# A change to a kernel

A Trainium2 kernel in raw Bass. Each change is traced through the code before it is run; then its result is given, and at the end why.

## The inputs

From the reference program:

~~~python
kernel_name = 'mk_vit_tower_d4_tok_img1024_r4_1d1927'
~~~

The reference program's inputs, by name, type and shape:

~~~text
x: float32 [16, 3, 96, 96]
L0_tok_cls_token: float32 [1, 1, 256]
L0_tok_cls_pos_embedding: float32 [1, 1, 256]
L0_tok_ln1_g: float32 [768]
L0_tok_ln1_b: float32 [768]
L0_tok_W: float32 [768, 256]
L0_tok_bias: float32 [256]
L0_tok_ln2_g: float32 [256]
L0_tok_ln2_b: float32 [256]
L0_attn_Wq: float32 [256, 256]
L0_attn_bq: float32 [256]
L0_attn_Wk: float32 [256, 256]
L0_attn_bk: float32 [256]
L0_attn_Wv: float32 [256, 256]
L0_attn_bv: float32 [256]
L0_attn_Wo: float32 [256, 256]
L0_attn_bo: float32 [256]
L0_attn_Weq: float32 [256, 256]
L0_attn_beq: float32 [256]
L0_attn_Wek: float32 [256, 256]
L0_attn_bek: float32 [256]
L0_attn_amp_w: float32 [16, 256]
L0_attn_amp_b: float32 [16]
L0_attn_ph_w: float32 [16, 256]
L0_attn_ph_b: float32 [16]
L0_attn_mix_w: float32 [16, 16, 16]
L0_attn_mix_b: float32 [16, 16]
L0_attn_ln_g: float32 [256]
L0_attn_ln_b: float32 [256]
L0_ffn_router_weight: float32 [16, 256]
L0_ffn_router_bias: float32 [16]
L0_ffn_gate_up_proj: float32 [16, 256, 512]
L0_ffn_gate_up_bias: float32 [16, 512]
L0_ffn_down_proj: float32 [16, 256, 256]
L0_ffn_down_bias: float32 [16, 256]
L1_attn_wq: float32 [2, 256, 128]
L1_attn_wk: float32 [2, 256, 128]
L1_attn_wv: float32 [2, 256, 128]
L1_attn_wo: float32 [2, 128, 256]
L1_ffn_Wr: float32 [256, 8]
L1_ffn_W1: float32 [8, 256, 352]
L1_ffn_W2: float32 [8, 256, 352]
L1_ffn_W3: float32 [8, 352, 256]
L2_attn_Wq: float32 [256, 256]
L2_attn_bq: float32 [256]
L2_attn_Wk: float32 [256, 256]
L2_attn_bk: float32 [256]
L2_attn_Wv: float32 [256, 256]
L2_attn_bv: float32 [256]
L2_attn_Wo: float32 [256, 256]
L2_attn_bo: float32 [256]
L2_ffn_w_ln1: float32 [256]
L2_ffn_w_ln2: float32 [256]
L2_ffn_W_kvd: float32 [256, 64]
L2_ffn_W_qd: float32 [256, 64]
L2_ffn_W_ku: float32 [64, 128]
L2_ffn_W_qu: float32 [64, 128]
L2_ffn_W_vu: float32 [64, 256]
L2_ffn_W_ropeq: float32 [64, 128]
L2_ffn_W_ropek: float32 [256, 128]
L2_ffn_W_o: float32 [256, 256]
L2_ffn_Wg_s: float32 [256, 256]
L2_ffn_Wu_s: float32 [256, 256]
L2_ffn_Wd_s: float32 [256, 256]
L2_ffn_Wg_r: float32 [7, 256, 256]
L2_ffn_Wu_r: float32 [7, 256, 256]
L2_ffn_Wd_r: float32 [7, 256, 256]
L2_ffn_W_router: float32 [256, 7]
L2_ffn_routing_bias: float32 [7]
L3_attn_in_proj_weight: float32 [768, 256]
L3_attn_in_proj_bias: float32 [768]
L3_attn_out_proj_weight: float32 [256, 256]
L3_attn_out_proj_bias: float32 [256]
L3_ffn_router_w: float32 [8, 256]
L3_ffn_w1: float32 [8, 256, 1024]
L3_ffn_w2: float32 [8, 1024, 256]
~~~

## The kernel

This version passes the check below. Parts that the changes do not touch are left out, as marked.

~~~python
from contextlib import ExitStack
import numpy as np
import concourse.bass as bass
from concourse import mybir
F32 = mybir.dt.float32
F32R = mybir.dt.float32r
U32 = mybir.dt.uint32
ALU = mybir.AluOpType
ACT = mybir.ActivationFunctionType
AX = mybir.AxisListType
P = 128
IMAGES, SEQ, D = 16, 37, 256
GRID, PATCH, CHANNELS = 6, 16, 3
PATCH_DIM = CHANNELS * PATCH * PATCH
TOKENS = IMAGES * SEQ
TILES = -(-TOKENS // P)
PADDED = TILES * P
LAST = TOKENS - (TILES - 1) * P
HALF = TOKENS // 2
Q_COLS = PADDED + 64
KT = D // P
PK = PATCH_DIM // P
HEADS, HD = 16, 16
HPT = P // HD
EPS = 1e-5
REP = 3
BLOCKS = -(-HEADS // REP)
PAIR = 64 + SEQ
L0_E, L0_TOP, L0_ALPHA, L0_LIMIT = 16, 4, 1.702, 7.0
L0_BIASES = 4
L1_E, L1_HID, L1_PAD = 8, 352, 384
L2_E = 8
L3_E, L3_FF, L3_TOP = 8, 1024, 2
CHUNK = TOKENS * L3_TOP // L3_E
HCH = CHUNK // 2
L3_GROUPS = -(-SEQ // 4)
def offsets(parts):
    at, out = 0, {}
# ... lines 39 to 53 left out
WEIGHT_AT, FIRST_COLS = offsets(WEIGHTS["tok"] + WEIGHTS["l0"])
# ... lines 55 to 59 left out
WEIGHT_ROOM = FIRST_COLS + max(offsets(WEIGHTS[layer])[1] for layer in ("l1", "l3"))
COL_AT, COL_COLS = offsets([
    ("ln1_g", PK), ("ln1_b", PK), ("l0_bq", 2), ("l0_bk", 2), ("l0_beq", 2), ("l0_bek", 2), ("l0_bv", 2),
    ("l2_bq", 2), ("l2_bk", 2), ("w_ln1", 2), ("w_ln2", 2), ("l3_bq", 2), ("l3_bk", 2)])
ROW_AT, ROW_COLS = offsets([
# ... lines 65 to 67 left out
CONST_AT, CONST_COLS = offsets([
    ("ident", P), ("half", 2), ("minus_half", 2), ("ones", P), ("before", P), ("headmask", HPT), ("headmask4", 4), ("vmask37", HEADS), ("vmask16", HEADS),
# ... lines 70 to 76 stand in the diff
def constants():
    f = np.float32
# ... lines 79 to 116 left out
    rows = np.zeros((PADDED, D), f)
# ... lines 118 to 127 left out
    c["within"] = np.tile(np.arange(CHUNK, dtype=f)[None], (P, 1))
    c["chunk_at"] = np.tile(np.arange(L3_E, dtype=f)[None] * CHUNK, (P, 1))
    numbers = np.ones((P, TILES, 2), f)
# ... lines 131 to 137 stand in the diff
        c[f"upto{e}"] = np.tile((np.arange(e)[None] <= np.arange(e)[:, None]).astype(f).reshape(1, -1), (P, 1))
    for e in (16, 8, 7):
# ... lines 140 to 145 left out
def ordered(eng, sem, start=0):
    count = [0]
    def signal(ins):
        ins.then_inc(sem, 1)
        count[0] += 1
    def wait():
        eng.wait_ge(sem, start + count[0])
    def link(ins):
        signal(ins)
        wait()
    return link, signal, wait, count
def spread(ap, pattern, shape, **sizes):
    return ap.rearrange(pattern, **sizes).broadcast_to(shape)
def pipeline(eng, total, late, step, first=None):
# ... lines 160 to 169 left out
def build(nc, a, out):
    with ExitStack() as ctx:
        names = set()
        retired = []
        def sb(name, shape, dt=F32, where=ctx):
            return where.enter_context(nc.sbuf_tensor(name, shape, dt))
        def sem(name, where=None):
            assert name not in names
            names.add(name)
            if where is None:
                return ctx.enter_context(nc.semaphore(name))
            retired.append(nc.alloc_semaphore(name))
            return retired[-1]
# ... lines 183 to 186 left out
        ps = ctx.enter_context(nc.psum_tensor("ps", [P, 8, 512], F32))
        w_sb = sb("w_sb", [P, WEIGHT_ROOM])
# ... lines 189 to 197 left out
        def weight(name, k=KT):
            at, width = WEIGHT_AT[name]
            return w_sb[:, at:at + width].rearrange("p (k n) -> p k n", k=k)
# ... lines 201 to 206 left out
        def const(name):
            at, width = CONST_AT[name]
            return const_sb[:, at:at + width]
        ident = const("ident")
# ... lines 211 to 215 left out
        GROUPS = ((0, 2), (2, 4), (4, TILES))
        def group_stats(dve, link, signal, wait, bufs, src, tiles, s_var, rms=False, parts=1):
# ... lines 218 to 238 left out
        def norm_parts(src, dst, rms=False, scale=None):
# ... lines 240 to 291 left out
        def normalise(src, dst, rms=False, scale=None):
# ... lines 293 to 306 left out
        def load(sp, layer):
            parts = WEIGHTS[layer]
# ... lines 309 to 315 stand in the diff
        def fetch(sp, name, width, e, u):
            sp.dma_start(expert_w[:, u, 0:width], a[name][bass.ds(e, 1), :, :].rearrange("e p n -> p (e n)"))\
                .then_inc(s_w[u], 16)
        def tokens():
            with ExitStack() as st:
# ... lines 321 to 324 left out
                s_pat = [sem(f"tok_pat{t}") for t in range(TILES)]
# ... lines 326 to 481 left out
        def by_image(sp, v_rep, copies, s_vrep, parts):
            src = v_dram[0:TOKENS, :].rearrange("(b j) d -> j b d", j=SEQ)
            for part, (b0, b1) in enumerate(parts):
                for q in range(copies):
                    for j0, j1 in ((0, WIDE), (WIDE, SEQ)):
                        sp.dma_start(v_rep[q * SEQ + j0:q * SEQ + j1, b0:b1, :], src[j0:j1, b0:b1, :])\
                            .then_inc(s_vrep[part], 16)
# ... lines 489 to 504 left out
        def attend(tag, placed, later, ctx_fm, q_fm, k_fm, eq_fm=None, ek_fm=None, mask=None, mask_op=None, scale=1.0):
# ... lines 506 to 509 left out
            FULL = BLOCKS * REP * SEQ
# ... lines 511 to 670 left out
        def project(tag, layer, jobs, v_terms, v_bias=None, v_tm=None, pads=(), between=None, prepare=None, then=None, split=None,
# ... lines 672 to 676 left out
            RING = 4
# ... lines 678 to 1272 left out
                sem(f"{tag}_r{n}", st) for n in ("mm", "chain", "raw", "exp", "fronts", "gates"))
# ... lines 1274 to 1371 left out
        def first_split(tag, mt, where, clipped=False):
            up = 2 * KT * mt * P
            up_hi, up_lo = (sb(f"{tag}_up0_{n}", [P, up], F32R, where=where) for n in ("hi", "lo"))
            bias_sb = sb(f"{tag}_bias_sb", [P, 2, L0_BIASES], where=where) if clipped else None
            s_whi, s_wlo, s_bias = (sem(f"{tag}_{n}", where) for n in ("whi", "wlo", "bias"))
            ready = (1 + fetched[0]) * 16
            def high(act):
                act.wait_ge(s_w[0], ready)
                act.activation(up_hi[:, :], expert_w[:, 0, 0:up], ACT.Copy).then_inc(s_whi, 1)
                if clipped:
                    at = up + mt * D
                    act.activation(bias_sb[:, 0, :], expert_w[:, 0, at:at + L0_BIASES], ACT.Copy).then_inc(s_bias, 1)
            def low(pool):
                pool.wait_ge(s_whi, 1)
                pool.tensor_tensor(up_lo[:, :], expert_w[:, 0, 0:up], up_hi[:, :].bitcast(F32), ALU.subtract)\
                    .then_inc(s_wlo, 1)
            return up_hi, up_lo, bias_sb, s_whi, s_wlo, s_bias, high, low
        def experts(tag, w_in, E, mt, gates, routing, split, clipped=False, down_b=None, residual=None, shared=None,
                    following=None):
# ... lines 1391 to 1682 left out
        def tiled_experts(tag, w_in, E, top, widths, router, bias=None, clipped=False, down_b=None, following=None):
            NT = (TOKENS * top + E * (P - 1)) // P
            RING, ROWS, YS = 4, 4, 3
            MT, H = len(widths), sum(widths)
            down_at = 2 * KT * H
            width = down_at + MT * D
# ... lines 1689 to 1694 stand in the diff
            y_rows = nc.dram_tensor(f"{tag}_y_scratch", [NT * P + top * PADDED, D], F32).ap()
# ... lines 1696 to 1701 stand in the diff
                picked = sb(f"{tag}_picked", [P, top, TILES, E], where=st)
# ... lines 1703 to 1717 stand in the diff
                spare = sb(f"{tag}_spare", [P, NT], where=st)
                to_row = sb(f"{tag}_to_row", [P, NT], where=st)
                rows_u = sb(f"{tag}_rows_u", [P, NT, 2], U32, where=st)
                share = sb(f"{tag}_share", [P, top, TILES], where=st)
# ... lines 1722 to 1725 left out
                hid = sb(f"{tag}_hid", [P, 2, MT * P], where=st)
                y_tm = sb(f"{tag}_y_tm", [P, YS, D], where=st)
                back = sb(f"{tag}_back", [P, top, TILES, D], where=st)
                up_sb = sb(f"{tag}_up_sb", [P, 2, MT * P], where=st) if clipped else None
                gate_fm = sb(f"{tag}_gate_fm", [E, PADDED], where=st) if down_b is not None else None
                gates = sb(f"{tag}_gates", [P, TILES, E], where=st) if down_b is not None else None
                if many:
                    fronts = [sb(f"{tag}_front{i}", [P, TILES, 2 * E], where=st) for i in range(3)]
# ... lines 1734 to 1746 stand in the diff
                s_x = [sem(f"{tag}_x{u}", st) for u in range(ROWS)]
                s_y = [sem(f"{tag}_y{u}", st) for u in range(YS)]
                s_back = [sem(f"{tag}_back{t}", st) for t in range(TILES)]
# ... lines 1750 to 1755 stand in the diff
                        sp.dma_start(x_dram.rearrange("(t p) d -> p t d", p=P), xn[:, :, :]).then_inc(s_xd, 16)
                        sp.wait_ge(s_expert, 1)
# ... lines 1758 to 1772 stand in the diff
                                fetch(sp, name, next_width, u, u)
                    @block.gpsimd
                    def _(pool):
                        pool.memset(chosen[:, TILES, :].bitcast(F32), 0.0).then_inc(s_zero, 1)
# ... lines 1777 to 1785 stand in the diff
                        slots_4 = spread(const("slot_no")[:, 0:top], "p (i a o) -> p i a o", [P, top, TILES, NT],
# ... lines 1787 to 1789 left out
                        for c, what in enumerate((tokens_4, slots_4)):
                            pool.tensor_tensor(marks_5[:, :, :, c, :], in_4, what, ALU.mult).then_inc(s_marks, 1)
# ... lines 1792 to 1811 left out
                    def _(pe):
# ... lines 1813 to 1816 left out
                        mm.then_inc(s_mm, 1)
                        pe.wait_ge(s_tables, 2)
                        pe.wait_ge(s_zero, 1)
                        pe.wait_ge(s_chosen, 1)
# ... lines 1821 to 1825 left out
                                           start=False, stop=(j == TILES))
# ... lines 1827 to 1847 stand in the diff
                                pe.wait_ge(s_xfm, n - 1)
# ... lines 1849 to 1851 left out
                            mm.then_inc(s_xt, 1)
                        turn(0)
                        for n in range(NT + 1):
                            if n < NT:
                                pe.wait_ge(s_ring[n % RING], 16 * (n // RING + 1))
                                pe.wait_ge(s_xfm, n + 1)
                                for which, s_made in ((0, s_gate), (1, s_up)):
                                    if n >= 1:
                                        if clipped:
                                            pe.wait_ge(s_upb if which else s_least, MT * n)
                                        else:
                                            pe.wait_ge(s_hid if which else s_silu, NP * n)
# ... lines 1864 to 1868 left out
                                                           start=(k == 0), stop=(k == KT - 1))
# ... lines 1870 to 1880 stand in the diff
                                    c = down_at + m * D
                                    mm = pe.matmul(ps[:, 4 + e % 2, 0:D], hid[0:widths[m], e % 2, m * P:(m + 1) * P],
# ... lines 1883 to 1895 stand in the diff
                            if n >= 2:
# ... lines 1897 to 1906 stand in the diff
                                act.wait_ge(s_least, MT * (n + 1))
                                act.activation(gate_sb[:, n % 2, :], gate_sb[:, n % 2, :], ACT.Silu, scale=L0_ALPHA)\
                                    .then_inc(s_silu, 1)
                                act.wait_ge(s_up, n + 1)
                                if n >= 2:
                                    act.wait_ge(s_hid, n - 1)
# ... lines 1913 to 1916 left out
                            if n < NT and not clipped:
                                act.wait_ge(s_gate, n + 1)
                                if n >= 2:
                                    act.wait_ge(s_hid, NP * (n - 1))
                                for rows, c0, c1 in parts:
                                    act.activation(gate_sb[0:rows, n % 2, c0:c1], ps[0:rows, 0, c0:c1], ACT.Silu)\
# ... lines 1923 to 1934 stand in the diff
                        link, signal, wait, _ = ordered(dve, s_chain)
                        red3 = spread(red[:, :], "p (t o) -> p t o", [P, TILES, E], o=1)
                        score = lg[:, :, :]
                        signal(dve.tensor_scalar(spare[:, :], const("spare")[:, 0:NT], float(PADDED - NT * P), None,
                                                 ALU.add))
                        dve.wait_ge(s_mm, 1)
                        logits = ps[:, 7, 0:TILES * E].rearrange("p (t e) -> p t e", t=TILES)
                        if bias is None:
                            link(dve.tensor_copy(score, logits))
# ... lines 1944 to 1956 stand in the diff
                            link(dve.scalar_tensor_tensor(out=chosen[:, 0:TILES, :], in0=rank[:, :, :], scalar=float(top),
                                                          in1=valid, op0=ALU.is_lt, op1=ALU.mult))
                            dve.sem_inc(s_chosen, 1)
                            for i in range(top):
                                signal(dve.tensor_scalar(pick[:, i, :, :], rank[:, :, :], float(i), None, ALU.is_equal))
                            wait()
# ... lines 1963 to 1969 left out
                        def by_limit():
# ... lines 1971 to 1983 left out
                            link(dve.scalar_tensor_tensor(out=equal, in0=so_far, scalar=float(top), in1=equal,
                                                          op0=ALU.is_le, op1=ALU.mult))
# ... lines 1986 to 1993 stand in the diff
                                                   spread(const("slot_no")[:, 0:top], "p (i a o) -> p i a o", wide,
                                                          a=1, o=1), ALU.is_equal))
# ... lines 1996 to 2002 left out
                        dve.wait_ge(s_cnt, 1)
# ... lines 2004 to 2006 left out
                                               spread(const("tile_from")[:, 0:TILES], "p (a j) -> p a j",
                                                      [P, E, TILES], a=1), ALU.is_gt))
                        link(dve.tensor_reduce(count[:, :], over[:, :, :], AX.X, ALU.add))
# ... lines 2010 to 2020 stand in the diff
                        dve.tensor_scalar(tile_e[:, :], number[:, :], float(E - 1), None, ALU.min).then_inc(s_expert, 1)
                        link(dve.tensor_tensor(picked[:, :, :, :], pick[:, :, :, :],
                                               spread(at_e[:, :, :], "p (a t) e -> p a t e", [P, top, TILES, E], a=1),
# ... lines 2024 to 2040 stand in the diff
                        link(dve.tensor_copy(sums[:, :, :], sums_ps))
                        signal(dve.scalar_tensor_tensor(out=to_row[:, :], in0=sums[:, 1, :], scalar=0.0,
                                                        in1=spare[:, :], op0=ALU.is_equal, op1=ALU.mult))
                        link(dve.scalar_tensor_tensor(out=sums[:, 0, :], in0=sums[:, 1, :], scalar=float(PADDED),
# ... lines 2045 to 2062 stand in the diff
                                if n >= 2:
                                    dve.wait_ge(s_hid, n - 1)
# ... lines 2065 to 2073 left out
                                dve.wait_ge(s_silu, n + 1)
                                if n >= 2:
                                    dve.wait_ge(s_down, n - 1)
# ... lines 2077 to 2082 stand in the diff
                            if n >= 2:
                                dve.wait_ge(s_down, n - 1)
# ... lines 2085 to 2100 stand in the diff
            RING, ROWS = 4, 4
            base = list(fetched)
            width = KT * L3_FF + L3_FF // P * D
            MT = L3_FF // P
            with ExitStack() as st:
                lg = sb("l3_lg", [P, TILES, E], where=st)
                cnt = sb("l3_cnt", [P, TILES, E], where=st)
                pick = sb("l3_pick", [P, 2, TILES, E], where=st)
# ... lines 2109 to 2131 left out
                    sem(f"l3r_{n}", st) for n in ("mm", "chain", "m", "cnt", "e", "idx", "xd", "no", "hits", "sums",
                                                  "rows"))
# ... lines 2134 to 2137 left out
                    sem(f"l3c_{n}", st) for n in ("xt", "xfm", "up", "hid", "down", "yfm", "yt", "ytm"))
# ... lines 2139 to 2300 left out
                                signal(dve.tensor_scalar(first_hit[:, t, :], const("within"), place_in[:, n, 0, t:t + 1],
                                                         None, ALU.is_equal))
                            wait()
                            for t in range(TILES):
                                signal(dve.scalar_tensor_tensor(out=hits[:, n % 2, t, :], in0=const("within"),
                                                                scalar=place_in[:, n, 1, t:t + 1],
                                                                in1=first_hit[:, t, :], op0=ALU.is_equal,
                                                                op1=ALU.subtract))
# ... lines 2309 to 2386 left out
        with ExitStack() as st:
# ... lines 2388 to 2400 left out
            attend("l0a", placed, range(HEADS), ctx_fm, q_fm, k_fm, eq_fm, ek_fm, mask=const("decay"), scale=0.25)
# ... lines 2402 to 2411 stand in the diff
            for w, dst in (("l1_q", q_fm), ("l1_k", k_fm)):
                for terms, _, d, _, _, _ in plain(w, dst):
# ... lines 2414 to 2429 stand in the diff
        x0n = sb("mla_x0n", [P, TILES, D], where=st0)
        with ExitStack() as st:
# ... lines 2432 to 2434 left out
            project("l2p", "l2", plain("l2_q", q_fm, "l2_bq") + plain("l2_k", k_fm, "l2_bk"), value_terms("l2_v"),
                    row("l2_bv"), pads=(q_fm[:, :, TOKENS:],), prepare=placed[3],
                    then=lambda sp: placed[4](sp, range(HPT)), split=split, layers=("l3",))
# ... lines 2438 to 2486 left out
def layout(i):
# ... lines 2488 to 2559 left out
    def experts(*parts):
        return np.ascontiguousarray(np.concatenate(
# ... lines 2562 to 2568 stand in the diff
    return {
# ... lines 2570 to 2572 left out
        "consts": constants(),
# ... lines 2574 to 2581 stand in the diff
def kernel(**inputs):
# ... lines 2583 to 2593 left out
~~~

## The check

Each version is built for the chip and then run in the instruction-level simulator with its race detector on. The run must end, and the outputs must be finite and agree with the reference within bounds. A version can fail by a data race, a semaphore race, a deadlock, NaN or inf, wrong values, a read of memory that it has not written, or a refusal by the build. The simulator fills memory that was never written with NaN and refuses most reads of bytes that still belong to an earlier tile.

## Change 1, to the kernel above

~~~diff
--- before.py
+++ after.py
@@ -70,7 +70,7 @@
     ("decay", SEQ), ("sparse", SEQ), ("causal", SEQ), ("cos1", SEQ), ("sin1", SEQ), ("cos2", SEQ),
     ("sin2", SEQ), ("pe", TILES * D), ("is_patch", TILES), ("is_cls", TILES), ("valid", TILES),
     ("earlier16", 256), ("earlier8", 64), ("earlier7", 49), ("within", CHUNK), ("chunk_at", L3_E),
-    ("token_no", 2 * TILES), ("slot_no", 4), ("tile_from", 40), ("tile_no", 40), ("spare", 40), ("upto8", 64),
+    ("token_no", 2 * TILES), ("slot_no", 4), ("tile_from", 8), ("tile_no", 40), ("spare", 40), ("upto8", 64),
     ("upto16", 256)])
 FIRST_CONST = CONST_AT["ones"][0]
 FIRST_ROW = ROW_AT["l0_bv"][0]
@@ -131,7 +131,7 @@
     numbers[:, :, 0] = np.arange(PADDED, dtype=f).reshape(TILES, P).T
     c["token_no"] = numbers
     c["slot_no"] = np.tile(np.arange(1, 5, dtype=f)[None], (P, 1))
-    c["tile_from"] = np.tile(np.arange(40, dtype=f)[None] * P, (P, 1))
+    c["tile_from"] = np.tile(np.arange(8, dtype=f)[None] * P, (P, 1))
     c["tile_no"] = np.tile(np.arange(40, dtype=f)[None], (P, 1))
     c["spare"] = (np.arange(40)[None] * P + i128[:, None]).astype(f)
     for e in (16, 8):
@@ -309,7 +309,7 @@
             to, at = WEIGHT_AT[parts[0][0]][0], WEIGHT_FROM[parts[0][0]][0]
             width = sum(WEIGHT_FROM[parts[-1][0]]) - at
             sp.dma_start(w_sb[:, to:to + width], a["weights"][:, at:at + width]).then_inc(loaded[layer], 16)
-        l0_width, l1_width, l3_width = 3 * KT * D, 2 * KT * L1_PAD + L1_PAD // P * D, 4096
+        l0_width, l3_width = 3 * KT * D, 4096
         expert_w = sb("expert_w", [P, 2, 4096])
         s_w = [sem("expert_w0"), sem("expert_w1")]
         fetched = [0, 0]
@@ -1689,6 +1689,7 @@
             bias_at = width
             width += L0_BIASES if clipped else 0
             many = E == 16
+            ROUND = float(2 ** 23)
             full = [m for m in range(MT) if widths[m] == P]
             parts = [(P, 0, len(full) * P)] + [(widths[m], m * P, (m + 1) * P) for m in range(MT) if widths[m] < P]
             NP = len(parts)
@@ -1696,6 +1697,7 @@
             with ExitStack() as st:
                 lg = sb(f"{tag}_lg", [P, TILES, E], where=st)
                 red = sb(f"{tag}_red", [P, TILES], where=st)
+                probs = sb(f"{tag}_probs", [P, TILES, E], where=st)
                 tables = sb(f"{tag}_tables", [P, 2, P], F32R, where=st)
                 chosen = sb(f"{tag}_chosen", [P, TILES + 1, E], F32R, where=st)
                 pick = sb(f"{tag}_pick", [P, top, TILES, E], where=st)
@@ -1703,15 +1705,16 @@
                 over = sb(f"{tag}_over", [P, E, TILES], where=st)
                 upto = sb(f"{tag}_upto", [P, E, E], where=st)
                 count, ends, starts = (sb(f"{tag}_{n}", [P, E], where=st) for n in ("count", "ends", "starts"))
-                past = sb(f"{tag}_past", [1, NT, E], where=st)
-                number = sb(f"{tag}_number", [1, NT], where=st)
-                tile_e = sb(f"{tag}_tile_e", [1, NT], U32, where=st)
+                past = sb(f"{tag}_past", [NT, E], where=st)
+                number = sb(f"{tag}_number", [NT, 1], where=st)
+                tile_e = sb(f"{tag}_tile_e", [NT, 1], U32, where=st)
                 at_e = sb(f"{tag}_at_e", [P, TILES, E], where=st)
                 at = sb(f"{tag}_at", [P, top * TILES], where=st)
-                from_tile = sb(f"{tag}_from_tile", [P, top * TILES, NT + 1], where=st)
+                nearest = sb(f"{tag}_nearest", [P, top * TILES], where=st)
                 tile_of = sb(f"{tag}_tile_of", [P, top * TILES], where=st)
                 row_of = sb(f"{tag}_row_of", [P, top * TILES], where=st)
-                hits = sb(f"{tag}_hits", [P, top * TILES, P], F32R, where=st)
+                hits = sb(f"{tag}_hits", [P, top, TILES, P], F32R, where=st)
+                diag = sb(f"{tag}_diag", [P, top * TILES, P], where=st)
                 in_tile = sb(f"{tag}_in_tile", [P, top * TILES, NT], where=st)
                 marks = sb(f"{tag}_marks", [P, top * TILES, 2, NT], F32R, where=st)
                 sums = sb(f"{tag}_sums", [P, 2, NT], where=st)
@@ -1734,13 +1737,13 @@
                     best = sb(f"{tag}_best", [P, TILES, 8], where=st)
                     above = sb(f"{tag}_above", [P, TILES, E], where=st)
                     higher = sb(f"{tag}_higher", [P, TILES], where=st)
-                (s_mm, s_chain, s_raw, s_exp, s_tables, s_zero, s_chosen, s_cnt, s_expert, s_from, s_in, s_marks,
+                (s_mm, s_chain, s_raw, s_exp, s_tables, s_zero, s_chosen, s_cnt, s_expert, s_in, s_marks,
                  s_hits, s_sums, s_rows, s_to, s_xd) = (
                     sem(f"{tag}_r{n}", st) for n in ("mm", "chain", "raw", "exp", "tables", "zero", "chosen", "cnt",
-                                                     "expert", "from", "in", "marks", "hits", "sums", "rows", "to",
+                                                     "expert", "in", "marks", "hits", "sums", "rows", "to",
                                                      "xd"))
-                s_xt, s_xfm, s_gate, s_up, s_silu, s_hid, s_down, s_ytm, s_add = (
-                    sem(f"{tag}_{n}", st) for n in ("xt", "xfm", "gate", "up", "silu", "hid", "down", "ytm", "add"))
+                s_xt, s_xfm, s_gate, s_up, s_silu, s_hid, s_down, s_ytm, s_add, s_diag, s_sum = (
+                    sem(f"{tag}_{n}", st) for n in ("xt", "xfm", "gate", "up", "silu", "hid", "down", "ytm", "add", "diag", "sum"))
                 s_least, s_upb, s_clip, s_gates, s_gt, s_gfm, s_db, s_dbadd = (
                     sem(f"{tag}_{n}", st) for n in ("least", "upb", "clip", "gates", "gt", "gfm", "db", "dbadd"))
                 s_ring = [sem(f"{tag}_ring{u}", st) for u in range(RING)]
@@ -1750,6 +1753,12 @@
                 vector, gpsimd, tensor, scalar = norm_parts(h, xn)
                 real = [P if t < TILES - 1 else LAST for t in range(TILES)]
                 pairs = [(i, t) for i in range(top) for t in range(TILES)]
+                def bring_back(eng, tiles):
+                    for u in range(YS):
+                        eng.wait_ge(s_y[u], 16 * len(range(u, NT, YS)))
+                    src = y_rows[NT * P:, :].rearrange("(i t p) d -> p i t d", i=top, p=P)
+                    for t in tiles:
+                        eng.dma_start(back[0:real[t], :, t, :], src[0:real[t], :, t, :]).then_inc(s_back[t], 16)
                 with nc.Block() as block:
                     @block.sync
                     def _(sp):
@@ -1758,15 +1767,13 @@
                         for n in range(NT):
                             if n >= RING:
                                 sp.wait_ge(s_down, n - RING + 1)
-                            e = sp.value_load(tile_e[0:1, n:n + 1], min_val=0, max_val=E - 1)
+                            elif n == 2:
+                                sp.wait_ge(s_x[1], 16)
+                            e = sp.value_load(tile_e[n:n + 1, 0:1], min_val=0, max_val=E - 1)
                             sp.dma_start(ring[:, n % RING, :],
                                          a[w_in][bass.ds(e, 1), :, :].rearrange("e p n -> p (e n)"))\
                                 .then_inc(s_ring[n % RING], 16)
-                        for u in range(YS):
-                            sp.wait_ge(s_y[u], 16 * len(range(u, NT, YS)))
-                        src = y_rows[NT * P:, :].rearrange("(i t p) d -> p i t d", i=top, p=P)
-                        for t in range(TILES):
-                            sp.dma_start(back[0:real[t], :, t, :], src[0:real[t], :, t, :]).then_inc(s_back[t], 16)
+                        bring_back(sp, range(0, TILES, 2))
                         if following is not None:
                             name, next_width = following
                             for u in range(2):
@@ -1777,9 +1784,6 @@
                         if many:
                             for front in fronts[0:2]:
                                 pool.memset(front[:, :, 0:E], 0.0).then_inc(s_zero, 1)
-                        pool.wait_ge(s_from, 1)
-                        pool.tensor_tensor(in_tile[:, :, :], from_tile[:, :, 0:NT], from_tile[:, :, 1:], ALU.subtract)\
-                            .then_inc(s_in, 1)
                         pool.wait_ge(s_in, 1)
                         tokens_4 = spread(const("token_no").rearrange("p (t i) -> p t i", i=2)[:, :, 0],
                                           "p (a t o) -> p a t o", [P, top, TILES, NT], a=1, o=1)
@@ -1827,21 +1831,31 @@
                         mm.then_inc(s_cnt, 1)
                         pe.wait_ge(s_marks, 2)
                         for j, (i, t) in enumerate(pairs):
-                            pe.wait_ge(s_hits, j + 1)
-                            mm = pe.matmul(ps[:, 7, 0:2 * NT], hits[0:real[t], j, :],
+                            pe.wait_ge(s_hits, i + 1)
+                            mm = pe.matmul(ps[:, 7, 0:2 * NT], hits[0:real[t], i, t, :],
                                            marks[0:real[t], j, :, :].rearrange("p c n -> p (c n)"),
                                            start=(j == 0), stop=(j == len(pairs) - 1))
                         mm.then_inc(s_sums, 1)
-                        if down_b is not None:
-                            pe.wait_ge(s_gates, 1)
-                            for t in range(TILES):
-                                mm = pe.transpose(ps[0:E, t // 4, (t % 4) * P:(t % 4 + 1) * P], gates[:, t, :], ident)
-                            mm.then_inc(s_gt, 1)
-                            pe.wait_ge(s_gfm, 2)
-                            for t in range(TILES):
-                                mm = pe.matmul(ps[:, 4 + t // 2, (t % 2) * D:(t % 2 + 1) * D],
-                                               gate_fm[:, t * P:(t + 1) * P], down_b, start=True, stop=True)
-                            mm.then_inc(s_db, 1)
+                        def down_bias(n):
+                            if n in (1, 2):
+                                if n == 1:
+                                    pe.wait_ge(s_gates, 1)
+                                    pe.wait_ge(s_to, 1)
+                                else:
+                                    pe.wait_ge(s_gfm, 1)
+                                t0, t1 = ((0, 4), (4, TILES))[n - 1]
+                                for t in range(t0, t1):
+                                    mm = pe.transpose(ps[0:E, 7, (t - t0) * P:(t - t0 + 1) * P], gates[:, t, :], ident)
+                                mm.then_inc(s_gt, 1)
+                            if 3 <= n < 6:
+                                if n == 3:
+                                    pe.wait_ge(s_gfm, 2)
+                                else:
+                                    pe.wait_ge(s_dbadd, GROUPS[n - 4][1])
+                                for t in range(*GROUPS[n - 3]):
+                                    mm = pe.matmul(ps[:, 6, (t % 2) * D:(t % 2 + 1) * D], gate_fm[:, t * P:(t + 1) * P],
+                                                   down_b, start=True, stop=True)
+                                mm.then_inc(s_db, 1)
                         def turn(n):
                             pe.wait_ge(s_x[n % ROWS], 16 * (n // ROWS + 1))
                             if n >= 2:
@@ -1870,11 +1884,11 @@
                                     mm.then_inc(s_made, 1)
                             if n + 1 < NT:
                                 turn(n + 1)
+                            if down_b is not None:
+                                down_bias(n)
                             if n >= 1:
                                 e = n - 1
                                 pe.wait_ge(s_hid, NP * (e + 1))
-                                if e == 0 and down_b is not None:
-                                    pe.wait_ge(s_dbadd, TILES)
                                 if e >= 2:
                                     pe.wait_ge(s_ytm, e - 1)
                                 for m in range(MT):
@@ -1883,13 +1897,22 @@
                                                    ring[0:widths[m], e % RING, c:c + D],
                                                    start=(m == 0), stop=(m == MT - 1))
                                 mm.then_inc(s_down, 1)
+                        pe.wait_ge(s_ytm, NT)
+                        pe.wait_ge(s_diag, len(pairs))
+                        for t in range(TILES):
+                            pe.wait_ge(s_back[t], 16)
+                            for i in range(top):
+                                mm = pe.matmul(ps[:, 4 + t // 2, (t % 2) * D:(t % 2 + 1) * D],
+                                               diag[0:real[t], i * TILES + t, :], back[0:real[t], i, t, :],
+                                               start=(i == 0), stop=(i == top - 1))
+                            mm.then_inc(s_sum, 1)
                         tensor(pe)
                     @block.scalar
                     def _(act):
                         for i, table in enumerate(("before", "ones")):
                             act.activation(tables[:, i, :], const(table), ACT.Copy).then_inc(s_tables, 1)
                         act.wait_ge(s_raw, 1)
-                        act.activation(lg[:, :, :], lg[:, :, :], ACT.Exp).then_inc(s_exp, 1)
+                        act.activation(probs[:, :, :], probs[:, :, :], ACT.Exp).then_inc(s_exp, 1)
                         act.preload_act_table(ACT.Silu)
                         def copy_x(n):
                             act.wait_ge(s_xt, n + 1)
@@ -1897,10 +1920,6 @@
                                 act.wait_ge(s_up, n - 1)
                             act.activation(xg_fm[:, n % 2, :, :].rearrange("p k r -> p (k r)"),
                                            ps[:, 2 + n % 2, 0:KT * P], ACT.Copy).then_inc(s_xfm, 1)
-                        if down_b is not None:
-                            act.wait_ge(s_gt, 1)
-                            for part, (c0, c1) in enumerate(((0, 512), (512, PADDED))):
-                                act.activation(gate_fm[:, c0:c1], ps[0:E, part, 0:c1 - c0], ACT.Copy).then_inc(s_gfm, 1)
                         copy_x(0)
                         for n in range(NT + 1):
                             if n < NT and clipped:
@@ -1923,12 +1942,17 @@
                                         .then_inc(s_silu, 1)
                             if n + 1 < NT:
                                 copy_x(n + 1)
+                            if down_b is not None and n in (1, 2):
+                                c0, c1 = ((0, 512), (512, PADDED))[n - 1]
+                                act.wait_ge(s_gt, n)
+                                act.activation(gate_fm[:, c0:c1], ps[0:E, 7, 0:c1 - c0], ACT.Copy).then_inc(s_gfm, 1)
                             if n >= 1:
                                 e = n - 1
                                 act.wait_ge(s_down, e + 1)
                                 if e >= YS:
                                     act.wait_ge(s_y[e % YS], 16 * (e // YS))
                                 act.activation(y_tm[:, e % YS, :], ps[:, 4 + e % 2, 0:D], ACT.Copy).then_inc(s_ytm, 1)
+                        bring_back(act, range(1, TILES, 2))
                         scalar(act)
                     @block.vector
                     def _(dve):
@@ -1944,13 +1968,24 @@
                         else:
                             link(dve.tensor_tensor(score, logits, spread(bias, "p (a e) -> p a e", [P, TILES, E], a=1),
                                                    ALU.add))
-                        link(dve.tensor_reduce(red[:, :], score, AX.X, ALU.max))
-                        link(dve.tensor_tensor(score, score, red3, ALU.subtract))
-                        dve.sem_inc(s_raw, 1)
-                        dve.wait_ge(s_exp, 1)
-                        link(dve.tensor_reduce(red[:, :], score, AX.X, ALU.add))
-                        link(dve.reciprocal(red[:, :], red[:, :]))
-                        link(dve.tensor_tensor(score, score, red3, ALU.mult))
+                        def raise_scores():
+                            link(dve.tensor_reduce(red[:, :], score, AX.X, ALU.max))
+                            link(dve.tensor_tensor(probs[:, :, :], score, red3, ALU.subtract))
+                            dve.sem_inc(s_raw, 1)
+                        def shares():
+                            dve.wait_ge(s_exp, 1)
+                            link(dve.tensor_reduce(red[:, :], probs[:, :, :], AX.X, ALU.add))
+                            link(dve.reciprocal(red[:, :], red[:, :]))
+                            link(dve.tensor_tensor(probs[:, :, :], probs[:, :, :], red3, ALU.mult))
+                            if down_b is not None:
+                                dve.tensor_tensor(gates[:, :, :], chosen[:, 0:TILES, :].bitcast(F32), probs[:, :, :],
+                                                  ALU.mult).then_inc(s_gates, 1)
+                            link(dve.tensor_tensor(picked[:, :, :, :], pick[:, :, :, :],
+                                                   spread(probs[:, :, :], "p (a t) e -> p a t e", [P, top, TILES, E], a=1),
+                                                   ALU.mult))
+                            link(dve.tensor_reduce(share[:, :, :], picked[:, :, :, :], AX.X, ALU.add))
+                            if clipped:
+                                link(dve.tensor_scalar(share[:, :, :], share[:, :, :], 1.0 / L0_ALPHA, None, ALU.mult))
                         valid = spread(const("valid"), "p (t o) -> p t o", [P, TILES, E], o=1)
                         def by_rank():
                             rank = ranks(tag, st, link, signal, dve, score, E)
@@ -1986,8 +2021,6 @@
                             link(dve.tensor_tensor(fronts[0][:, :, E:], above[:, :, :], equal, ALU.add))
                             link(dve.tensor_tensor(chosen[:, 0:TILES, :], fronts[0][:, :, E:], valid, ALU.mult))
                             dve.sem_inc(s_chosen, 1)
-                            dve.tensor_tensor(gates[:, :, :], fronts[0][:, :, E:], score, ALU.mult).then_inc(s_gates, 1)
-                            wait()
                             slot = running_sum()
                             wide = [P, top, TILES, E]
                             link(dve.tensor_tensor(pick[:, :, :, :], spread(slot, "p (a t) e -> p a t e", wide, a=1),
@@ -2010,11 +2043,9 @@
                         link(dve.tensor_tensor(upto[:, :, :], spread(count[:, :], "p (o f) -> p o f", [P, E, E], o=1),
                                                const(f"upto{E}").rearrange("p (e f) -> p e f", e=E), ALU.mult))
                         link(dve.tensor_reduce(ends[:, :], upto[:, :, :], AX.X, ALU.add))
-                        signal(dve.tensor_tensor(past[:, :, :], spread(ends[0:1, :], "p (o e) -> p o e", [1, NT, E], o=1),
-                                                 spread(const("tile_no")[0:1, 0:NT], "p (n o) -> p n o", [1, NT, E], o=1),
-                                                 ALU.is_le))
+                        signal(dve.tensor_scalar(past[:, :], ends[0:NT, :], const("spare")[0:NT, 0:1], None, ALU.is_le))
                         link(dve.tensor_tensor(starts[:, :], ends[:, :], count[:, :], ALU.subtract))
-                        signal(dve.tensor_reduce(number[:, :], past[:, :, :], AX.X, ALU.add))
+                        signal(dve.tensor_reduce(number[:, :], past[:, :], AX.X, ALU.add))
                         link(dve.scalar_tensor_tensor(out=at_e[:, :, :],
                                                       in0=spread(starts[:, :], "p (o e) -> p o e", [P, TILES, E], o=1),
                                                       scalar=float(P), in1=before, op0=ALU.mult, op1=ALU.add))
@@ -2024,17 +2055,23 @@
                                                ALU.mult))
                         link(dve.tensor_reduce(at[:, :].rearrange("p (i t) -> p i t", i=top), picked[:, :, :, :], AX.X,
                                                ALU.add))
-                        link(dve.tensor_tensor(from_tile[:, :, :],
-                                               spread(at[:, :], "p (n o) -> p n o", [P, top * TILES, NT + 1], o=1),
-                                               spread(const("tile_from")[:, 0:NT + 1], "p (a j) -> p a j",
-                                                      [P, top * TILES, NT + 1], a=1), ALU.is_ge))
-                        dve.sem_inc(s_from, 1)
-                        link(dve.tensor_reduce(tile_of[:, :], from_tile[:, :, 1:NT], AX.X, ALU.add))
+                        link(dve.tensor_scalar(nearest[:, :], at[:, :], 1.0 / P, 0.5 - 0.5 / P, ALU.mult, ALU.subtract))
+                        link(dve.tensor_scalar(nearest[:, :], nearest[:, :], ROUND, None, ALU.add))
+                        link(dve.tensor_scalar(tile_of[:, :], nearest[:, :], ROUND, None, ALU.subtract))
+                        shape = [P, top * TILES, NT]
+                        dve.tensor_tensor(in_tile[:, :, :], spread(tile_of[:, :], "p (n o) -> p n o", shape, o=1),
+                                          spread(const("tile_no")[:, 0:NT], "p (a n) -> p a n", shape, a=1),
+                                          ALU.is_equal).then_inc(s_in, 1)
                         link(dve.scalar_tensor_tensor(out=row_of[:, :], in0=tile_of[:, :], scalar=-float(P),
                                                       in1=at[:, :], op0=ALU.mult, op1=ALU.add))
-                        for j in range(top * TILES):
-                            dve.tensor_scalar(hits[:, j, :], const("within")[:, 0:P], row_of[:, j:j + 1], None,
-                                              ALU.is_equal).then_inc(s_hits, 1)
+                        shape = [P, TILES, P]
+                        for i in range(top):
+                            own = row_of[:, i * TILES:(i + 1) * TILES]
+                            dve.tensor_tensor(hits[:, i, :, :],
+                                              spread(const("within")[:, 0:P], "p (a r) -> p a r", shape, a=1),
+                                              spread(own, "p (t o) -> p t o", shape, o=1), ALU.is_equal)\
+                                .then_inc(s_hits, 1)
+                        raise_scores()
                         dve.wait_ge(s_sums, 1)
                         sums_ps = ps[:, 7, 0:2 * NT].rearrange("p (c n) -> p c n", c=2)
                         dve.tensor_copy(rows_u[:, :, 0], sums_ps[:, 0, :]).then_inc(s_rows, 1)
@@ -2045,18 +2082,16 @@
                                                       in1=sums[:, 0, :], op0=ALU.mult, op1=ALU.add))
                         dve.scalar_tensor_tensor(out=rows_u[:, :, 1], in0=sums[:, 0, :], scalar=float(NT * P - PADDED),
                                                  in1=to_row[:, :], op0=ALU.add, op1=ALU.add).then_inc(s_to, 1)
-                        link(dve.tensor_tensor(picked[:, :, :, :], pick[:, :, :, :],
-                                               spread(score, "p (a t) e -> p a t e", [P, top, TILES, E], a=1),
-                                               ALU.mult))
-                        link(dve.tensor_reduce(share[:, :, :], picked[:, :, :, :], AX.X, ALU.add))
-                        if clipped:
-                            link(dve.tensor_scalar(share[:, :, :], share[:, :, :], 1.0 / L0_ALPHA, None, ALU.mult))
-                        if down_b is not None:
-                            dve.wait_ge(s_db, 1)
-                            for t in range(TILES):
-                                dve.tensor_tensor(h[:, t, :], ps[:, 4 + t // 2, (t % 2) * D:(t % 2 + 1) * D],
-                                                  h[:, t, :], ALU.add).then_inc(s_dbadd, 1)
-                            dve.wait_ge(s_dbadd, TILES)
+                        shares()
+                        def between(n):
+                            if n < len(pairs):
+                                dve.tensor_scalar(diag[:, n, :], ident, share[:, n // TILES, n % TILES:n % TILES + 1], None,
+                                                  ALU.mult).then_inc(s_diag, 1)
+                            if down_b is not None and 3 <= n < 6:
+                                dve.wait_ge(s_db, n - 2)
+                                for t in range(*GROUPS[n - 3]):
+                                    dve.tensor_tensor(h[:, t, :], ps[:, 6, (t % 2) * D:(t % 2 + 1) * D], h[:, t, :],
+                                                      ALU.add).then_inc(s_dbadd, 1)
                         for n in range(NT):
                             if clipped:
                                 dve.wait_ge(s_gate, n + 1)
@@ -2077,6 +2112,7 @@
                                 dve.scalar_tensor_tensor(out=hid[:, n % 2, :], in0=up_sb[:, n % 2, :], scalar=1.0,
                                                          in1=gate_sb[:, n % 2, :], op0=ALU.add, op1=ALU.mult)\
                                     .then_inc(s_hid, 1)
+                                between(n)
                                 continue
                             dve.wait_ge(s_up, n + 1)
                             dve.wait_ge(s_silu, NP * (n + 1))
@@ -2085,16 +2121,16 @@
                             for rows, c0, c1 in parts:
                                 dve.tensor_tensor(hid[0:rows, n % 2, c0:c1], ps[0:rows, 1, c0:c1],
                                                   gate_sb[0:rows, n % 2, c0:c1], ALU.mult).then_inc(s_hid, 1)
+                            between(n)
+                        if down_b is not None:
+                            dve.wait_ge(s_dbadd, TILES)
                         def ready(dve, g):
                             for t in range(*GROUPS[g]):
-                                dve.wait_ge(s_back[t], 16)
-                            for i in range(top):
-                                for t in range(*GROUPS[g]):
-                                    x = h[0:real[t], t, :]
-                                    signal(dve.scalar_tensor_tensor(out=x, in0=back[0:real[t], i, t, :],
-                                                                    scalar=share[0:real[t], i, t:t + 1], in1=x,
-                                                                    op0=ALU.mult, op1=ALU.add))
-                                wait()
+                                dve.wait_ge(s_sum, t + 1)
+                                x = h[0:real[t], t, :]
+                                signal(dve.tensor_tensor(x, ps[0:real[t], 4 + t // 2, (t % 2) * D:(t % 2 + 1) * D], x,
+                                                         ALU.add))
+                            wait()
                         vector(dve, ready)
         def chunked_experts():
             E = L3_E
@@ -2402,10 +2438,8 @@
             project_out("l0o", ctx_fm, "l0_o", row("l0_bo"), xn, (h, xn), affine=(row("l0_ln_g"), row("l0_ln_b")))
         at = WEIGHT_AT["l0_down_b"][0]
         tiled_experts("l0e", "l0_experts", L0_E, L0_TOP, (P, P), weight("l0_router"), row("l0_rb"), clipped=True,
-                      down_b=w_sb[0:L0_E, at:at + D], following=("l1_experts", l1_width))
+                      down_b=w_sb[0:L0_E, at:at + D], following=("l2_experts", l0_width))
         recycle()
-        st_l = ExitStack()
-        split = first_split("l1e", L1_PAD // P, st_l)
         with ExitStack() as st:
             q_fm, k_fm, ctx_fm = (sb(f"l1_{n}", [P, KT, PADDED], where=st) for n in ("q_fm", "k_fm", "ctx_fm"))
             jobs = []
@@ -2414,16 +2448,11 @@
                     jobs.append((terms, "swap", d, None, const("cos1"), const("sin1")))
             v_img, s_vimg = sb("l1_v_img", [P, IMAGES, D], where=st), sem("l1_vimg", st)
             project("l1p", "l1", jobs, value_terms("l1_v"), pads=(q_fm[:, :, TOKENS:], ctx_fm[:, :, TOKENS:]),
-                    then=lambda sp: by_image(sp, v_img, 1, (s_vimg,), ((0, IMAGES),)), split=split,
+                    then=lambda sp: by_image(sp, v_img, 1, (s_vimg,), ((0, IMAGES),)),
                     layers=("l2", "mla"))
             attend_wide((v_img, s_vimg), ctx_fm, q_fm, k_fm, 1.0 / P)
             project_out("l1o", ctx_fm, "l1_o", None, h, (h, xn))
-        with ExitStack() as st:
-            gates = sb("l1_gates", [P, TILES, L1_E], where=st)
-            experts("l1e", "l1_experts", L1_E, L1_PAD // P, gates,
-                    lambda st: router_of("l1", st, L1_E, 2, weight("l1_router"), None, gates[:, :, :], "softmax"),
-                    split, following=("l2_experts", l0_width))
-        st_l.close()
+        tiled_experts("l1e", "l1_experts", L1_E, 2, (P, P, L1_HID - 2 * P), weight("l1_router"))
         recycle()
         st0 = ExitStack()
         split = first_split("l2e", 2, st0)
@@ -2562,7 +2591,6 @@
             [p.reshape(p.shape[0], -1, P, p.shape[2]).transpose(0, 2, 1, 3).reshape(p.shape[0], P, -1)
              for p in parts], 2))
     gu = i["L0_ffn_gate_up_proj"]
-    pad_out = ((0, 0), (0, 0), (0, L1_PAD - L1_HID))
     pad_in = ((0, 0), (0, L1_PAD - L1_HID), (0, 0))
     def with_shared(shared, routed):
         return np.concatenate([i[f"L2_ffn_{shared}"][None], i[f"L2_ffn_{routed}"]], 0)
@@ -2574,8 +2602,7 @@
         "l0_experts": np.concatenate([
             experts(gu[:, :, :D], gu[:, :, D:], i["L0_ffn_down_proj"]),
             i["L0_ffn_gate_up_bias"].reshape(L0_E, L0_BIASES, P).transpose(0, 2, 1)], 2),
-        "l1_experts": experts(np.pad(i["L1_ffn_W2"], pad_out), np.pad(i["L1_ffn_W1"], pad_out),
-                              np.pad(i["L1_ffn_W3"], pad_in)),
+        "l1_experts": experts(i["L1_ffn_W2"], i["L1_ffn_W1"], np.pad(i["L1_ffn_W3"], pad_in)),
         "l2_experts": experts(with_shared("Wg_s", "Wg_r"), with_shared("Wu_s", "Wu_r"), with_shared("Wd_s", "Wd_r")),
         "l3_experts": experts(i["L3_ffn_w1"], i["L3_ffn_w2"]),
     }
~~~

### Trace

1. Hunks in order.
 - `tile_from` shrinks to 8 columns. `l1_width` goes.
 - `ROUND = float(2 ** 23)`, `probs`, `nearest` and `diag` are added. `from_tile` goes.
 - `past`, `number` and `tile_e` turn to one partition per tile. `hits` becomes [P, top, TILES, P].
 - `s_from` goes; `s_diag` and `s_sum` are added.
 - `bring_back` splits the return loads between SP and ACT. The `value_load` index moves.
 - Pool's production of `in_tile` moves to DVE.
 - PE: `down_bias(n)` uses banks 7 and 6, and a final diagonal sum uses banks 4 to 6.
 - ACT: Exp on `probs`, and gate copies from bank 7.
 - DVE: softmax is deferred, the tile number is found by rounding, and `between(n)` and a new `ready` are added.
 - Layer 1 moves to `tiled_experts`, with matching weight layouts.

2. Sizes. TOKENS = 16*37 = 592, TILES = 5, PADDED = 640, LAST = 80. For l0, NT = (2368+2032)//128 = 34 with 20 pairs. For l1, NT = (1184+1016)//128 = 17 with 10 pairs. The remaining printed use of `tile_from` takes 5 columns, and 8 suffice.

3. Does `tile_e` hold the right expert? `const("spare")[0:NT, 0:1]` is column 0 of `arange(40)*P + i128`, which is the partition number n. `ends[0:NT,:] <= n` is summed over E, and the later `link` waits cover `number` before `tile_e`. SP waits `s_expert` 1 before loading partition n, n = 0..33. The same values come out as before.

4. Does the rounding give floor(at/128)? The lines are `nearest = at * 1/P - (0.5 - 0.5/P)`, then `+ ROUND`, then `- ROUND`. For at = 128k+r the first gives k + r/128 - 127/256. Middle trip, k = 5, r = 0: 4.50390625. Adding 8388608 lands above 2^23, where fp32 spacing is 1, giving 8388613 and then tile 5. For r = 127 the value is 5.496, again 5. Tiles k >= 1 are correct.

5. First trip, k = 0, r = 0: the value is -0.49609375. The sum 8388607.50390625 lies below 2^23, where fp32 spacing is 0.5. The nearest representable number is 8388607.5, so subtracting ROUND gives -0.5, not 0. For r = 31 the value is -0.25390625, again -0.5. For r = 32 it is -0.24609375, which rounds to 0. Hence every assignment with at in 0..31 gets `tile_of` = -0.5. The Trainium skill, "VectorE: DVE Perf Modes", gives fp32 as the internal compute, so no wider intermediate saves it.

6. Do any real assignments have at in 0..31? `at_e` is `starts*P + before`, and starts is 0 for the first nonempty expert. The old test `at >= j*128`, with `within` beginning at 0, makes rows zero-based. The first nonempty expert receives at = 0 whatever the routing; with 2368 assignments over 16 experts some expert has at least 148, and the first one normally fills much of the range. Even one such assignment is enough.

7. What follows. `in_tile` compares -0.5 with `tile_no` 0..33 and is 0 everywhere for it. Both `marks` products, token and slot, are zero. `row_of` is 64 + at, but its hit multiplies zero marks. So rows 0..31 of the first tile get sums of 0. `to_row` treats sums[:,1] == 0 as spare and sends those rows into the first NT*P rows of `y_rows`. Nothing else writes the dropped (slot, token) rows above NT*P.

8. `bring_back` reads `y_rows[NT * P:]` for all real tokens and all slots. The scratch is fresh DRAM under a tag name, and no printed line fills it beforehand. The dropped rows therefore carry the NaN fill into `back`. The new matmul `diag[...] x back[...]` sums over the real partitions: a NaN row times a zero off the diagonal is also NaN, so whole tile columns turn NaN in PSUM and then in `h`.

9. Are the deferred scores safe? `raise_scores` links the subtraction into `probs` before `s_raw`. ACT runs Exp in place, and `shares` waits `s_exp`. `score` stays raw, and the selection uses only its order. `chosen` has the valid mask for `gates`. This closes.

10. Bank 7: its first down-bias transpose waits `s_to` 1, and `sums_ps` has been copied through linked instructions before that increment. The n = 2 transposes wait `s_gfm` 1. Bank 6: group 1 waits `s_dbadd` 2 and group 2 waits 4, matching GROUPS ends. All matmuls of a group precede its single `s_db`. These counts meet: `s_gfm` 2, `s_db` 3, `s_dbadd` 5.

11. Final sums. `between` issues `diag` for n < 20 in l0 and n < 10 in l1, so `s_diag` reaches `len(pairs)` in both. PE waits `s_ytm` NT before writing banks 4 and 5. `s_back[t]` gets 16 once, even tiles from SP and odd from ACT, each after all scatters complete. No cycle appears.

12. Can DVE read bank 4 while PE writes it? `ready` waits `s_sum` t+1 and reads tile 0 in bank 4 columns 0:256. PE's tile 1 writes columns 256:512 of bank 4 after only `s_back[1]`. Nothing printed orders these two. The PSUM page of the Trainium skill says disjoint columns of one bank and quadrant still collide in time. This is possible on some schedules; the NaN load comes before it.

13. Layer 1: the widths (128, 128, 96) give up and gate columns of 352 each unpadded, and down rows padded to 384. That matches `down_at = 2*KT*352` and `MT*D`. The `l2_experts` prefetch of 1536 columns matches the later `first_split`.

14. Weighing. The bank 4 overlap comes after the NaN load. The rounding constant fails for the first 32 rows on every schedule, already in layer 0, and leaves scatter rows unwritten. The forecast is NaN carried from those rows through the diagonal matmul; a refusal named as an unwritten read is the nearest alternative.

Verdict before the run: it produces NaN or inf (chance of passing: 4 in 100).

### Result

The version produced NaN or inf.

~~~text
NonfiniteError: l0e_y_scratch has 8192 nan elements, 6.25%
~~~

## Trying a fix

Steps 5 to 8 found it: 32 dropped rows of 256 columns are the 8192 NaN elements, and 6.25% is their share of one [128, 4, 256] return load from `l0e_y_scratch`. `ROUND` must keep fp32 spacing at 1 on both sides. Step 12's bank overlap is closed too.

~~~diff
--- before.py
+++ after.py
@@ -1690,5 +1690,5 @@
             width += L0_BIASES if clipped else 0
             many = E == 16
-            ROUND = float(2 ** 23)
+            ROUND = float(3 * 2 ** 22)
             full = [m for m in range(MT) if widths[m] == P]
             parts = [(P, 0, len(full) * P)] + [(widths[m], m * P, (m + 1) * P) for m in range(MT) if widths[m] < P]
@@ -2127,5 +2127,5 @@
                         def ready(dve, g):
                             for t in range(*GROUPS[g]):
-                                dve.wait_ge(s_sum, t + 1)
+                                dve.wait_ge(s_sum, GROUPS[g][1])
                                 x = h[0:real[t], t, :]
                                 signal(dve.tensor_tensor(x, ps[0:real[t], 4 + t // 2, (t % 2) * D:(t % 2 + 1) * D], x,
~~~

With 12582912 every sum stays between 2^23 and 2^24, so -0.49609375 rounds to tile 0 and 0.49609375 does too; later tiles are unchanged. The group wait asks for 2, 4 and 5, all reached by PE without DVE, so no deadlock arises and each bank is full before it is read. No memory is added. The remaining risk is layer 1, newly on the tiled path with a 96-row part, whose code is partly left out and which the NaN may have hidden. Chance of passing: 84 in 100.

The patched version passed the check.

The pass confirms `float(3 * 2 ** 22)` together with the new `s_sum` wait; no run tested either hunk alone, and the patched version was not run on a chip. The constant cures the rounding fault. The wait closes the bank overlap of step 12, which no message had named. It gives up the overlap of DVE's add of one tile with PE's matmuls for the other tile in the same bank. The rest of the change stays. The try's "all reached by PE without DVE" is too wide: before its first sum PE waits for `s_diag` and `s_ytm`, which need DVE's work in the loop over `n`. DVE does that work before `ready`, so its waits on `s_sum` still close no cycle.

## Why change 1 failed

Adding and subtracting a constant rounds to whole numbers only while the sum stays where fp32 spacing is 1. A negative addend to 2^23 falls below that range; 12582912 leaves room on both sides. The rule is fp32 rounding applied to the code's numbers, with fp32 compute from the Trainium skill's VectorE page. Before the change, `tile_of` counted `ALU.is_ge` comparisons with `tile_from`, so nothing was rounded. A chip would lose the same contributions and read stale scratch rows (not run).

The trace in hindsight. The forecast was right; step 5 decided it. Step 14 places the NaN "through the diagonal matmul"; the message names `l0e_y_scratch`, so the check stopped at the scratch data, and step 8's matmul consequence is not run. Step 10 says `sums_ps` was "copied through linked instructions"; the `rows_u[:, :, 0]` copy only increments `s_rows`, and only the copy into `sums` is linked. Step 6's "normally fills much of the range" was a guess; the 8192 elements confirm 32 rows. Step 12's overlap was not reached in the failing version, so no run shows whether the check would report it. The result settles the doubt between NaN and a refused read.

To carry over. When floor is replaced by adding and subtracting a large constant in fp32, compute the sum for the smallest and largest inputs and look up the spacing there: with 2^23, a negative addend puts the sum below 2^23, where spacing is 0.5. Then follow the misplaced index to the rows it leaves unwritten.
